# A change to a kernel

A Trainium2 kernel in raw Bass. Each change is traced through the code before it is run; then its result is given, and at the end why.

## The inputs

From the reference program:

~~~python
kernel_name = 'mk_adj_seq_d4_adj_r2_c84df9'
~~~

The reference program's inputs, by name, type and shape:

~~~text
x: float32 [8, 1024, 256]
adj: float32 [8, 1024, 1024]
L0_gnn_fc_w: float32 [256, 256]
L0_gnn_fc_b: float32 [256]
L0_gnn_q_w: float32 [1, 256]
L0_gnn_q_b: float32 [1]
L0_gnn_k_w: float32 [1, 256]
L0_gnn_k_b: float32 [1]
L1_gnn_Wq: float32 [256, 256]
L1_gnn_bq: float32 [256]
L1_gnn_Wk: float32 [256, 256]
L1_gnn_bk: float32 [256]
L1_gnn_Wc: float32 [256, 256]
L1_gnn_gamma: float32 [256]
L1_gnn_beta: float32 [256]
L2_gnn_Wq: float32 [256, 256]
L2_gnn_bq: float32 [256]
L2_gnn_Wk: float32 [256, 256]
L2_gnn_bk: float32 [256]
L2_gnn_Wv: float32 [256, 256]
L2_gnn_bv: float32 [256]
L2_gnn_Wo: float32 [256, 256]
L2_gnn_bo: float32 [256]
L2_gnn_gamma: float32 [256]
L2_gnn_beta: float32 [256]
L3_gnn_Wq: float32 [256, 256]
L3_gnn_bq: float32 [256]
L3_gnn_Wk: float32 [256, 256]
L3_gnn_bk: float32 [256]
L3_gnn_Wv: float32 [256, 256]
L3_gnn_bv: float32 [256]
L3_gnn_Wo: float32 [256, 256]
L3_gnn_bo: float32 [256]
L3_gnn_g1: float32 [256]
L3_gnn_b1: float32 [256]
L3_gnn_g2: float32 [256]
L3_gnn_b2: float32 [256]
L3_gnn_Wf1: float32 [256, 1024]
L3_gnn_bf1: float32 [1024]
L3_gnn_Wf2: float32 [1024, 256]
L3_gnn_bf2: float32 [256]
~~~

## The kernel

This version passes the check below. Parts that the changes do not touch are left out, as marked.

~~~python
from contextlib import ExitStack
import concourse.bass as bass
from concourse import mybir
F32 = mybir.dt.float32
BF16 = mybir.dt.bfloat16
ACT = mybir.ActivationFunctionType
ALU = mybir.AluOpType
AX = mybir.AxisListType
P = 128
N = 1024
D = 256
T = N // P
C = D // P
HALF = 512
H = 8
DK = D // H
FF = 4 * D
F = FF // P
AUG = 3 * DK + 1
LAG = 3
RING = 4
POOL_TILES = (0, 2, 3, 5, 7)
DVE_TILES = tuple(t for t in range(T) if t not in POOL_TILES)
EARLY_EXPS = (1, 2, 5, 6)
EARLY_MASKS = (3, 4, 6, 7)
EPS = 1e-5
AUG_DMAS = 6
AUG_COUNT = 16 * 2 * AUG_DMAS
LOWEST = -3.0e38
LINEAR = [
    ("y1_t", range(4), "AD"), ("q1", range(4), "AD"), ("v1", range(4), "AD"),
    ("y2_t", range(2), "AD"), ("q2.0", range(1), "D"), ("k2.0", range(1), "D"),
# ... lines 33 to 40 left out
PART_UNITS = [(0, 0, 0), (0, 1, 0), (0, 0, 1), (0, 1, 1), (1, 0, 0), (1, 0, 1), (1, 1, 0), (1, 1, 1)]
UPPER = ("proj0", "q2.1", "k2.1", "v2", "q3.1", "k3.1", "v3")
UNITS = [(name, i, owners[i % len(owners)]) for name, units, owners in LINEAR for i in units]
PLACE = {(name, i): at for at, (name, i, _) in enumerate(UNITS)}
N_LIN = len(UNITS)
N_ACT = sum(o == "A" for _, _, o in UNITS)
N_DVE = N_LIN - N_ACT
LIN_BANKS = 4
def bank_of(name, i):
    return PLACE[(name, i)] % LIN_BANKS + (LIN_BANKS if name in UPPER else 0)
CONSTS = 8
NORM_ORDER = [(0, 0, 0), (0, 1, 0), (0, 2, 0), (0, 0, 1), (0, 1, 1), (0, 3, 0), (0, 2, 1), (0, 3, 1),
              *((1, i, 1) for i in range(4))]
SCALED_AFTER = {(1, 0): 0, (2, 0): 1, (0, 1): 2, (2, 1): 3}
NORMS = T + len(NORM_ORDER)
DVE_STEPS = 127
DVE_STEPS_START = 10
def emptied_before(name, i):
    at = PLACE[(name, i)]
    a = sum(o == "A" for _, _, o in UNITS[:at])
    return a, at - a
def build(nc, a, out):
    B = out.shape[0]
    with ExitStack() as ctx:
        def sb(name, shape, dt=F32):
            return ctx.enter_context(nc.sbuf_tensor(name, shape, dt))
        def sem(name):
            return ctx.enter_context(nc.semaphore(name))
        ps = ctx.enter_context(nc.psum_tensor("ps", [P, 8, HALF], F32))
        flat = ps[:, :, :].rearrange("p b n -> p (b n)")
        x_in = sb("x_in", [P, T, D])
        y = sb("y", [P, T, D])
        y_t = sb("y_t", [P, C, N])
        o_t = y_t
        values = sb("values", [P, T, D])
        x_hat = values
        mask = sb("mask", [P, T, N])
        sums_t = sb("sums_t", [P, C, N])
        region_q = sb("region_q", [P, 4096])
        region_k = sb("region_k", [P, 4096])
        region_p = sb("region_p", [P, 4096])
        q_aug = region_q[:, :].bitcast(BF16).rearrange("p (h n) -> p h n", h=H)
        k_aug = region_k[:, :].bitcast(BF16).rearrange("p (h n) -> p h n", h=H)
        probs = region_p[:, :].rearrange("p (r n) -> p r n", r=RING)
        parts = [region_p[:, 0:2 * N].bitcast(BF16).rearrange("p (s n) -> p s n", s=4),
                 sums_t[:, :, :].rearrange("p c n -> p (c n)").bitcast(BF16).rearrange("p (s n) -> p s n", s=4)]
# ... lines 87 to 89 left out
        q_t = region_q[:, 0:C * N].rearrange("p (c n) -> p c n", c=C)
        scores = region_p[:, 0:3 * N].rearrange("p (r n) -> p r n", r=3)
        x_t = region_q[:, 0:C * N].rearrange("p (c n) -> p c n", c=C)
        slack = sums_t
        probs_t = region_k[:, 0:2 * N].rearrange("p (r t q) -> p r t q", r=2, t=T)
        hidden = [region_q[:, :].rearrange("p (f n) -> p f n", f=4),
                  region_k[:, :].rearrange("p (f n) -> p f n", f=4)]
        fcw = region_q[:, 0:C * D].rearrange("p (c n) -> p c n", c=C)
        bias_rep = region_q[:, 1024:1024 + 3 * C * P].rearrange("p (s c n) -> p s c n", s=3, c=C)
        v_head = [sb(f"v_head{i}", [P, T, 2 * DK]) for i in range(2)]
        o_raw = [sb(f"o_raw{i}", [P, HALF]) for i in range(2)]
        row_max = [sb(f"row_max{i}", [P, T]) for i in range(2)]
        row_max_bf = [sb(f"row_max_bf{i}", [P, T], BF16) for i in range(2)]
        max_rows = [sb(f"max_rows{i}", [T, P], BF16) for i in range(2)]
        w = {n: sb(f"w_{n}", [P, C, D + (n == "fc")]) for n in
             ("fc", "q1", "k1", "c1", "q2", "k2", "v2", "o2", "q3", "k3", "v3", "o3")}
        wf1 = sb("wf1", [P, C, FF])
        wf2 = sb("wf2", [P, F, D])
        rows = {n: sb(f"r_{n}", [P, D]) for n in
# ... lines 109 to 124 left out
        ones = sb("ones", [P, P])
# ... lines 126 to 149 left out
        const_made = sem("const_made")
# ... lines 151 to 160 left out
        act_emptied = sem("act_emptied")
# ... lines 162 to 183 left out
        max_done = sem("max_done")
        max_cast = sem("max_cast")
        rows_done = sem("rows_done")
        rows_taken = sem("rows_taken")
        max_row_in = [sem(f"max_row_in{i}") for i in range(2)]
        st_done = sem("st_done")
        exp_done = sem("exp_done")
        masked_dve = sem("masked_dve")
        masked_pool = sem("masked_pool")
        v_ready = sem("v_ready")
        pv_done = sem("pv_done")
        o_out = sem("o_out")
        o_moved = [sem(f"o_moved{i}") for i in range(2)]
        inverted = sem("inverted")
        o_normal = sem("o_normal")
        residual = sem("residual")
        passed = sem("passed")
        stats_ready = sem("stats_ready")
        var_ready = sem("var_ready")
# ... lines 203 to 206 left out
        shifted = sem("shifted")
        normal = sem("normal")
        ff2_done = sem("ff2_done")
        ff2_emptied = sem("ff2_emptied")
        stored = sem("stored")
        per_graph = [(x_loaded, 16), (ones_loaded, 16), (lin_done, PLACE[("x_t", 0)]),
                     (act_emptied, emptied_before("x_t", 0)[0]), (x_biased, 1), (dve_emptied, N_DVE),
                     (dve_step, DVE_STEPS - DVE_STEPS_START), (hi_ready, 8 * C), (nat_done, 2 * H * T),
                     (max_done, 2 * H * T), (st_done, 2 * H * 2 * T), (exp_done, 2 * H * 2 * T),
                     (masked_dve, 2 * H * len(DVE_TILES)), (masked_pool, 2 * H * len(POOL_TILES)),
                     (pv_done, 2 * H * T), (o_normal, 6), (inverted, 4), (residual, 3), (ff2_done, 4), (ff2_emptied, 4), (stored, 64)]
        per_graph += [(s, 32) for s in mask_loaded] + [(s, AUG_COUNT) for s in aug_loaded]
        per_graph += [(s, 16 * H) for s in max_row_in] + [(s, 64 * H) for s in o_moved]
        per_graph += [(s, T) for s in (pen_ready, mask_used, s_done, slack_done, leaky_done, t_dve, y_ready, g_ready,
                                       e_ready, g3_ready)]
        per_graph += [(s, 2 * T) for s in (s_ready, p_ready, t_done, t_act, av_done, av_taken, normal)]
        per_graph += [(s, 2 * H) for s in (max_cast, rows_done, rows_taken, v_ready, o_out)]
        per_graph += [(normal_y, 4), (scaled, 4), (shifted, 4), (power_done, len(NORM_ORDER))]
        per_graph += [(s, NORMS) for s in (stats_ready, var_ready, rstd_ready)]
        def norm_count(b, layer, i, k):
            return b * NORMS + T + NORM_ORDER.index((layer, i, k)) + 1
        def att(b, layer, h, per, c):
            pair, k = h
            return (b * (2 * H) + pair * 2) * per + (layer * H + k) * per + c
        FIRST = (0, 0)
        def ahead(head, n=1):
            pair, k = head
            return pair, k + n
        def rows_moved(b, layer, h, i):
            return att(b, layer, h, 32, -32 * i)
        def max_rows_in(b, layer, h, i):
            return att(b, layer, h, 8, -8 * i)
        def number(head):
            pair, k = head
            return pair * 2 + k
        def times(b, per):
            return b[0] * per + b[1] * per if isinstance(b, tuple) else b * per
        def wait_lin(eng, b, name, i):
            eng.wait_ge(lin_done, times(b, N_LIN) + PLACE[(name, i)] + 1)
        def wait_emptied(eng, b, name, i):
            na, nd = emptied_before(name, i)
            if UNITS[PLACE[(name, i)]][2] == "A":
                eng.wait_ge(act_emptied, times(b, N_ACT) + na + 1)
            else:
                eng.wait_ge(dve_emptied, times(b, N_DVE) + nd + 1)
        def wait_all_emptied(eng, b, name, n):
            na, nd = emptied_before(name, n - 1)
            last_a = UNITS[PLACE[(name, n - 1)]][2] == "A"
            eng.wait_ge(act_emptied, times(b, N_ACT) + na + last_a)
            eng.wait_ge(dve_emptied, times(b, N_DVE) + nd + (not last_a))
        setup_dmas, weight_dmas = [], []
        block = ctx.enter_context(nc.Block())
        @block.sync
        def _(sp):
            def load(dst, src, first=False):
                sp.dma_start(dst, src).then_inc(setup_in if first else weights_in, 16)
                (setup_dmas if first else weight_dmas).append(1)
            def tiled(name):
                return a[name].rearrange("(c p) n -> p c n", p=P)
            def load_row(key, name, first=False):
                load(rows[key][:, :], a[name].rearrange("(a n) -> a n", a=1).broadcast_to([P, D]), first)
            def load_x(at):
                sp.dma_start(x_in[:, :, :], a["x"][at].rearrange("(t p) d -> p t d", p=P)).then_inc(x_loaded, 16)
            def load_adjacency(at, t):
                sp.dma_start(mask[:, t, :], a["adj"][at, t * P:(t + 1) * P, :]).then_inc(mask_loaded[t], 16)
            load(fcw, tiled("L0_gnn_fc_w"), True)
            for key, name in (("q_w", "L0_gnn_q_w"), ("k_w", "L0_gnn_k_w"), ("fc_b", "L0_gnn_fc_b"),
# ... lines 274 to 298 left out
            load(bf1[:, :], a["L3_gnn_bf1_columns"])
            sp.wait_ge(const_made, CONSTS)
            def graph(b, last):
                for t in range(T):
# ... lines 303 to 307 left out
                for layer in range(2):
                    def max_row(h):
                        if h >= 2:
                            sp.wait_ge(max_row_in[h % 2], max_rows_in(b, layer, (0, h), h % 2))
                            sp.sem_inc(passed, 1)
                        sp.wait_ge(rows_taken, att(b, layer, (0, h), 1, 1))
                        sp.dma_start(q_aug[AUG - 1:AUG, h, :], max_rows[h % 2][:, :]).then_inc(max_row_in[h % 2], 16)
                    for g in range(C):
                        wait_emptied(sp, b, "k" + "23"[layer] + "." + str(g), 1)
                        q_high, q_low, k_high, k_low = (parts[g][:, s, :] for s in range(4))
                        for j in range(4):
                            for aug, stack in ((q_aug, (q_high, q_low, q_high)), (k_aug, (k_high, k_high, k_low))):
                                for r, part in enumerate(stack):
                                    sp.dma_start(aug[r * DK:(r + 1) * DK, 4 * g + j, :],
                                                 part[j * DK:(j + 1) * DK, :]).then_inc(aug_loaded[4 * g + j], 16)
                            if (g, j) == (1, 0):
                                max_row(0)
# ... lines 325 to 350 left out
        def _(pe):
# ... lines 352 to 371 left out
            def turn(name, i, group):
                bank = free_bank(name, i)
                for j in range(4):
                    t = 4 * (i // 2) + j
                    last = nc.tensor.transpose(ps[:, bank, j * P:(j + 1) * P],
                                               group[:, t, (i % 2) * P:(i % 2 + 1) * P], ident[:, :])
                last.then_inc(lin_done, 1)
            def free_bank(name, i):
                bank = bank_of(name, i)
                for before, j, _ in reversed(UNITS[:PLACE[(name, i)]]):
                    if bank_of(before, j) == bank:
                        wait_emptied(pe, graph[0], before, j)
                        return bank
                pe.wait_ge(act_emptied, times(graph[0], N_ACT))
                pe.wait_ge(dve_emptied, times(graph[0], N_DVE))
                return bank
            def nodes_by(name, i, lhs, rhs, tiles):
                bank = 4 + i if name == "ff2" else free_bank(name, i)
                for j in range(2):
                    t = 2 * i + j
                    for c in range(tiles):
                        last = nc.tensor.matmul(ps[:, bank, j * D:(j + 1) * D], lhs(c, t), rhs[:, c, :],
                                                start=(c == 0), stop=(c == tiles - 1))
                last.then_inc(ff2_done if name == "ff2" else lin_done, 1)
            def features_by(name, i, weight, half, m):
                bank = free_bank(name, i)
                for c in range(C):
                    last = nc.tensor.matmul(ps[:, bank, :], weight[:, c, m * P:(m + 1) * P],
                                            y_t[:, c, half * HALF:(half + 1) * HALF],
                                            start=(c == 0), stop=(c == C - 1))
                last.then_inc(lin_done, 1)
            def output_products(b, layer, name):
                def product(i, j, c):
                    return nc.tensor.matmul(ps[:, bank_of(name, i), j * D:(j + 1) * D], y_tile(c, 2 * i + j),
                                            w[name][:, c, :], start=(c == 0), stop=(c == C - 1))
# ... lines 407 to 416 left out
            def y_tile(c, t):
                return y_t[:, c, t * P:(t + 1) * P]
            def attend(b, layer, t):
# ... lines 420 to 429 left out
                if t > 0:
# ... lines 431 to 438 left out
                    last.then_inc(av_done, 1)
            def head(b, layer, h, i, scores_two_ahead, first=False):
                for t in range(T):
                    rows_now = t == 2 and (scores_two_ahead or i == 0)
                    if rows_now:
                        pe.wait_ge(exp_done, att(b, layer, h, 2 * T, 2 * t))
                        rows_of_maxima(b, layer, ahead(h), 1 - i)
                    if scores_two_ahead:
                        scores_for_maximum(b, layer, ahead(h, 2), t)
                    if t == 0:
                        pe.wait_ge(max_row_in[i], max_rows_in(b, layer, ahead(h, 2), i))
                    for c in range(2):
                        if c == 1 and rows_now:
                            pe.wait_ge(rows_taken, att(b, layer, ahead(h), 1, 1))
                        if c == 1 and first and t == 0:
                            pe.wait_ge(rows_taken, att(b, layer, h, 1, 1))
                        pe.wait_ge(exp_done, att(b, layer, h, 2 * T, 2 * t + c - 1))
                        for m in range(2):
                            last = nc.tensor.matmul(ps[64 * m:64 * m + 64, 4 + c, :],
                                                    k_aug[0:AUG, number(h), t * P + 64 * m:t * P + 64 * m + 64],
                                                    q_aug[0:AUG, number(h), c * HALF:(c + 1) * HALF],
                                                    start=True, stop=True)
                        last.then_inc(st_done, 1)
                    if t >= LAG:
                        with_values(b, layer, h, i, t - LAG)
                    elif not first:
                        with_values(b, layer, ahead(h, -1), 1 - i, T - LAG + t)
            def scores_for_maximum(b, layer, h, t, wait=True):
                if wait:
                    pe.wait_ge(max_done, att(b, layer, h, T, t - 1))
                for c in range(2):
                    for m in range(2):
                        last = nc.tensor.matmul(ps[64 * m:64 * m + 64, 2 * (t % 2) + c, :],
                                                q_aug[0:AUG - 1, number(h), t * P + 64 * m:t * P + 64 * m + 64],
                                                k_aug[0:AUG - 1, number(h), c * HALF:(c + 1) * HALF],
                                                start=True, stop=True)
                last.then_inc(nat_done, 1)
            def rows_of_maxima(b, layer, h, i):
                pe.wait_ge(max_cast, att(b, layer, h, 1, 1))
                nc.tensor.transpose(ps[0:T, 5, 0:P // 2].bitcast(BF16), row_max_bf[i][:, :],
                                    ident_bf[:, :]).then_inc(rows_done, 1)
            def with_values(b, layer, h, i, t):
                if t in DVE_TILES:
                    pe.wait_ge(masked_dve, att(b, layer, h, len(DVE_TILES), DVE_TILES.index(t) + 1))
                else:
                    pe.wait_ge(masked_pool, att(b, layer, h, len(POOL_TILES), POOL_TILES.index(t) + 1))
                if t == 0:
                    pe.wait_ge(v_ready, att(b, layer, h, 1, 1))
                    pe.wait_ge(o_out, att(b, layer, h, 1, -1))
                for c in range(2):
                    last = nc.tensor.matmul(ps[64 * c:64 * c + 64, 6 + i, :], v_head[i][:, t, :],
                                            probs[:, t % RING, c * HALF:(c + 1) * HALF],
                                            start=(t == 0), stop=(t == T - 1))
                last.then_inc(pv_done, 1)
            def head_loaded(b, layer, h):
                pe.wait_ge(aug_loaded[h], b * AUG_COUNT + 16 * AUG_DMAS * (layer + 1))
            def heads(b, layer, v):
                head_loaded(b, layer, 0)
                for t in range(T):
                    scores_for_maximum(b, layer, FIRST, t, t >= 2)
# ... lines 499 to 522 left out
            def next_keys(b):
                graph[0] = b
                pe.wait_ge(x_loaded, b * 16 + 32)
                for i in range(4):
                    turn("x_t", i, x_in)
                wait_all_emptied(pe, b, "x_t", 4)
                for i in range(2):
                    bank = free_bank("key0", i)
                    for c in range(C):
                        last = nc.tensor.matmul(ps[:, bank, :], key_w[:, c, :], x_t[:, c, i * HALF:(i + 1) * HALF],
                                                start=(c == 0), stop=(c == C - 1))
                    last.then_inc(lin_done, 1)
            def next_values(b):
                for t in range(T):
                    bank = free_bank("proj0", t)
                    for c in range(C):
                        last = nc.tensor.matmul(ps[:, bank, 0:D + 1], x_t[:, c, t * P:(t + 1) * P], w["fc"][:, c, :],
                                                start=(c == 0), stop=(c == C - 1))
                    last.then_inc(lin_done, 1)
# ... lines 542 to 632 left out
        def _(act):
            def empty_copy(b, name, i, dst):
                wait_lin(act, b, name, i)
                nc.scalar.copy(dst, ps[:, bank_of(name, i), :]).then_inc(act_emptied, 1)
            def empty(b, name, i, dst, func=ACT.Identity, bias=0.0, scale=1.0):
                wait_lin(act, b, name, i)
                nc.scalar.activation(dst, ps[:, bank_of(name, i), :], func, bias=bias,
                                     scale=scale).then_inc(act_emptied, 1)
            def empty_turn(b, name, half):
                dst = y_t[:, 0, half * HALF:(half + 1) * HALF]
                if name == "y2_t":
                    empty_copy(b, name, 2 * half, dst)
                else:
                    k = {"y3_t": "1", "h_t": "2"}[name]
                    empty(b, name, 2 * half, dst, bias=cols["b" + k][:, 0:1], scale=cols["g" + k][:, 0:1])
            def copy_probs(b, layer, t):
                base = b * 2 * T + layer * T
                act.wait_ge(t_done, base + t + 1)
                act.wait_ge(av_done, base + (t - 1 if t >= 2 else 0))
                n = 1 if layer else 2
                nc.scalar.copy(probs_t[:, t % 2, 0:4 * n, :].rearrange("p t q -> p (t q)"),
                               flat[:, 4 * HALF:(4 + n) * HALF]).then_inc(t_act, 1)
            def adjacency_exp(b, t):
                if t >= 2:
                    act.wait_ge(g3_ready, b * T + t - 1)
                nc.scalar.activation(mask_exp[:, t % 2, :], mask[:, t, :], ACT.Exp, bias=minus_ones[:, 0:1],
                                     scale=2.0).then_inc(e_ready, 1)
            def head(b, layer, h, i, first=False, final=False, exps=()):
                for t in range(T):
                    if t == 2 and not final:
                        take_rows(b, layer, ahead(h), 1 - i)
                    for c in range(2):
                        act.wait_ge(st_done, att(b, layer, h, 2 * T, 2 * t + c + 1))
                        if c == 0:
                            act.wait_ge(pv_done, att(b, layer, h, T, t - RING + 1))
                        nc.scalar.activation(probs[:, t % RING, c * HALF:(c + 1) * HALF], ps[:, 4 + c, :], ACT.Exp,
                                             scale=DK ** -0.5).then_inc(exp_done, 1)
                    if t == LAG and not first:
                        take_sums(b, layer, ahead(h, -1), 1 - i)
                    if t in exps:
                        adjacency_exp(b, exps.index(t))
            def take_rows(b, layer, h, i):
                act.wait_ge(rows_done, att(b, layer, h, 1, 1))
                act.wait_ge(max_row_in[i], max_rows_in(b, layer, h, i))
                nc.scalar.copy(max_rows[i][:, :], ps[0:T, 5, 0:P // 2].bitcast(BF16)).then_inc(rows_taken, 1)
            def take_sums(b, layer, h, i):
                act.wait_ge(pv_done, att(b, layer, h, T, T))
                act.wait_ge(o_moved[i], rows_moved(b, layer, h, i))
                nc.scalar.copy(o_raw[i][:, :], ps[:, 6 + i, :]).then_inc(o_out, 1)
            act.wait_ge(const_made, CONSTS)
            def slack_of(b, t):
                act.wait_ge(s_ready, times(b, 2 * T) + t + 1)
                nc.scalar.activation(slack[:, t % 2, :], scores[:, t % 3, :], ACT.Identity,
                                     bias=slack_q[:, t:t + 1], scale=0.01).then_inc(slack_done, 1)
            def exp_of(b, t):
                act.wait_ge(leaky_done, times(b, T) + t + 1)
                nc.scalar.activation(scores[:, t % 3, :], scores[:, t % 3, :], ACT.Exp,
                                     bias=neg_top[:, t:t + 1], accum_out=denom[:, t:t + 1]).then_inc(p_ready, 1)
            def layer0_start(b):
                for t in range(2):
                    slack_of(b, t)
                exp_of(b, 0)
                slack_of(b, 2)
            def layer0(b):
                for t in range(T):
                    copy_probs(b, 0, t)
                    if t + 1 < T:
                        exp_of(b, t + 1)
                    if t + 3 < T:
                        slack_of(b, t + 3)
            def next_keys(b):
                for i in range(4):
                    empty_copy(b, "x_t", i, x_t[:, i % 2, i // 2 * HALF:(i // 2 + 1) * HALF])
                for i in range(2):
                    empty(b, "key0", i, key_row[:, i * HALF:(i + 1) * HALF], bias=qk_const[:, 1:2])
            def next_values(b, tiles):
                for t in tiles:
                    wait_lin(act, b, "proj0", t)
                    bank = bank_of("proj0", t)
                    nc.scalar.copy(values0[:, t, :], ps[:, bank, 0:D])
                    nc.scalar.activation(q_n[:, t:t + 1], ps[:, bank, D:D + 1], ACT.Identity,
                                         bias=qk_const[:, 0:1]).then_inc(act_emptied, 1)
            def whole(b, final):
                layer0(b)
# ... lines 717 to 722 left out
                for t in range(T + 1):
                    if t < T:
                        act.wait_ge(s_ready, b * 2 * T + T + t + 1)
                        s = scores[:, t % 3, :]
                        nc.scalar.activation(s, s, ACT.Exp, bias=neg_top[:, t:t + 1], scale=D ** -0.5,
# ... lines 728 to 730 left out
                for layer in range(2):
                    n = "23"[layer]
                    if layer == 0:
                        empty_turn(b, "y2_t", 0)
                    for u, (g, q_or_k, half) in enumerate(PART_UNITS):
                        if u == 2:
                            empty_turn(b, "y" + n + "_t", 1)
                        name = "qk"[q_or_k] + n
                        wait_lin(act, b, f"{name}.{g}", half)
                        nc.scalar.activation(parts[g][:, 2 * q_or_k, half * HALF:(half + 1) * HALF],
                                             ps[:, bank_of(f"{name}.{g}", half), :], ACT.Identity,
                                             bias=cols["b" + name][:, g:g + 1]).then_inc(hi_ready, 1)
                    for i in range(4):
                        empty_copy(b, "v" + n, i, values[:, 2 * i:2 * i + 2, :].rearrange("p t d -> p (t d)"))
                    take_rows(b, layer, FIRST, 0)
                    for h in range(2):
                        head(b, layer, (0, h), h, h == 0)
                    with act.Fori(1, H // 2 - 1) as pair:
                        for i in range(2):
                            head(b, layer, (pair, i), i)
                    for h in range(H - 2, H):
                        head(b, layer, (0, h), h % 2, final=h == H - 1,
                             exps=EARLY_EXPS if layer == 0 and h == H - 1 else ())
# ... lines 754 to 759 left out
                    for place, (at, i, k) in enumerate(NORM_ORDER):
                        if at == layer:
                            act.wait_ge(rstd_ready, norm_count(b, layer, i, k))
                            for t in (2 * i, 2 * i + 1):
                                last = nc.scalar.activation((y, x_hat)[k][:, t, :], y[:, t, :], ACT.Identity,
# ... lines 765 to 782 left out
            next_values(0, range(T))
            wait_emptied(act, 0, "proj0", T - 1)
            act.sem_inc(act_emptied, N_ACT - emptied_before("proj0", T - 1)[0] - 1)
            layer0_start(1)
            act.wait_ge(weights_in, 16 * len(weight_dmas))
            act.wait_ge(folded, C + 3)
            with act.Fori(1, B) as b:
                whole(b, False)
            whole(B, True)
        @block.vector
        def _(dve):
# ... lines 794 to 797 left out
            def then(ins):
                steps[0] += 1
                ins.then_inc(dve_step, 1)
                dve.wait_ge(dve_step, body[0] * DVE_STEPS + steps[0])
            def row(name, n):
                return rows[name][:, :].rearrange("p (a d) -> p a d", a=1).broadcast_to([P, n, D])
            def unit(name, i):
                wait_lin(dve, graph[0], name, i)
                return ps[:, bank_of(name, i), :]
            def empty_turn(name, half):
                dst = y_t[:, 1, half * HALF:(half + 1) * HALF]
                if name == "y2_t":
                    nc.vector.tensor_copy(dst, unit(name, 2 * half + 1)).then_inc(dve_emptied, 1)
                else:
                    k = {"y3_t": "1", "h_t": "2"}[name]
                    nc.vector.tensor_scalar(dst, unit(name, 2 * half + 1), cols["g" + k][:, 1:2],
                                            cols["b" + k][:, 1:2], ALU.mult, ALU.add).then_inc(dve_emptied, 1)
            def copy_probs(b, t):
                base = b * 2 * T + T
                dve.wait_ge(t_done, base + t + 1)
                dve.wait_ge(av_done, base + (t - 1 if t >= 2 else 0))
                nc.vector.tensor_copy(probs_t[:, t % 2, 4:8, :].rearrange("p t q -> p (t q)"), ps[:, 5, :])\
                  .then_inc(t_dve, 1)
            def variances(tiles, negate=False):
                for t in tiles:
                    last = nc.vector.bn_stats(stats[:, t, :], y[:, t, :])
# ... lines 824 to 833 left out
                nc.vector.tensor_scalar(var_eps[:, tiles[0]:tiles[-1] + 1], mean_var[:, tiles[0]:tiles[-1] + 1, 1],
                                        EPS, None, ALU.add).then_inc(var_ready, 1)
            def normalize(tiles, dst, behind):
                dve.wait_ge(rstd_ready, graph[0] * NORMS + norms[0] - behind + 1)
                for t in tiles:
                    last = nc.vector.tensor_scalar(dst[:, t, :], y[:, t, :], mean_var[:, t, 0:1], rstd[:, t:t + 1],
                                                   ALU.subtract, ALU.mult)
                then(last)
            def heads_moved(b, layer, g):
                for i in range(2):
                    dve.wait_ge(o_moved[i], rows_moved(b, layer, (0, 4 * g + 4 + i), i))
            def invert_sums(g, cut):
                return nc.vector.reciprocal(sums_t[:, g, cut], sums_t[:, g, cut])
            def make_mask3(b, t):
                dve.wait_ge(e_ready, b * T + t + 1)
                if t in DVE_TILES:
                    dve.wait_ge(masked_dve, att(b, 0, (0, H - 1), len(DVE_TILES), DVE_TILES.index(t) + 1))
                else:
                    dve.wait_ge(masked_pool, att(b, 0, (0, H - 1), len(POOL_TILES), POOL_TILES.index(t) + 1))
                nc.vector.scalar_tensor_tensor(mask[:, t, :], mask[:, t, :], 1.0 / 3.0, mask_exp[:, t % 2, :],
                                               ALU.add, ALU.mult).then_inc(g3_ready, 1)
            def head(b, layer, h, i, maxima_two_ahead, spare=None):
                for t in range(T):
                    if maxima_two_ahead:
                        maximum(b, layer, ahead(h, 2), i, t)
                    if t in DVE_TILES:
                        dve.wait_ge(exp_done, att(b, layer, h, 2 * T, 2 * t + 2))
                        p = probs[:, t % RING, :]
                        nc.vector.tensor_tensor(p, p, mask[:, t, :], ALU.mult).then_inc(masked_dve, 1)
                    if spare is not None:
                        spare(t)
                if maxima_two_ahead:
                    cast_maxima(b, layer, ahead(h, 2), i)
            def maximum(b, layer, h, i, t):
                dve.wait_ge(nat_done, att(b, layer, h, T, t + 1))
                nc.vector.tensor_reduce(row_max[i][:, t:t + 1], flat[:, (t % 2) * N:(t % 2 + 1) * N], AX.X, ALU.max)\
                  .then_inc(max_done, 1)
            def cast_maxima(b, layer, h, i):
                dve.wait_ge(max_done, att(b, layer, h, T, T))
                nc.vector.tensor_copy(row_max_bf[i][:, :], row_max[i][:, :]).then_inc(max_cast, 1)
            nc.vector.memset(ones[:, :], 1.0).then_inc(setup_dve, 1)
            nc.vector.memset(minus_one[:, :], -1.0).then_inc(const_made, 1)
            for i in range(2):
                last = nc.vector.memset(v_head[i][:, :, :], 1.0)
            last.then_inc(const_made, 1)
            nc.vector.memset(minus_ones[:, :], -1.0).then_inc(const_made, 1)
            nc.vector.memset(minus_half[:, :], -0.5).then_inc(const_made, 1)
            dve.wait_ge(setup_dve, 1)
            dve.wait_ge(setup_in, 16 * len(setup_dmas))
            for i, key in enumerate(("fc_b", "bv2", "bv3")):
                for c in range(C):
                    nc.vector.tensor_scalar(bias_rep[:, i, c, :], ones[:, :], cols[key][:, c:c + 1], None, ALU.mult)\
                      .then_inc(setup_dve, 1)
            dve.wait_ge(setup_mm, 1)
# ... lines 888 to 894 left out
            for i, key in enumerate(("bo2", "bo3")):
                nc.vector.tensor_tensor(rows[key][:, :], rows[key][:, :], ps[:, 4 + i, 0:D], ALU.add)\
                  .then_inc(const_made, 1)
            dve.wait_ge(const_made, CONSTS)
            def masked_top(b, t):
                s = scores[:, t % 3, :]
                dve.wait_ge(pen_ready, times(b, T) + t + 1)
                dve.sem_inc(passed, 1)
                then(nc.vector.tensor_tensor_reduce(s, s, key_row[:, :], 1.0, LOWEST, ALU.add, ALU.max,
                                                    top[:, t:t + 1]))
                then(nc.vector.tensor_scalar(top2[:, t:t + 1], top[:, t:t + 1], q_n[:, t:t + 1], None, ALU.add))
                then(nc.vector.scalar_tensor_tensor(top[:, t:t + 1], top2[:, t:t + 1], 0.01, top2[:, t:t + 1],
                                                    ALU.mult, ALU.max))
                nc.vector.tensor_scalar(neg_top[:, t:t + 1], top[:, t:t + 1], -1.0, None, ALU.mult)\
                  .then_inc(s_ready, 1)
            def leaky(b, t):
                s = scores[:, t % 3, :]
                dve.wait_ge(slack_done, times(b, T) + t + 1)
                nc.vector.scalar_tensor_tensor(s, s, q_n[:, t:t + 1], slack[:, t % 2, :], ALU.add, ALU.max)\
                  .then_inc(leaky_done, 1)
# ... lines 915 to 929 left out
            def start(b, before):
                wait_all_emptied(dve, before, "proj0", T)
                then(nc.vector.tensor_scalar(slack_q[:, :], q_n[:, :], 0.01, None, ALU.mult))
                masked_top(b, 0)
                masked_top(b, 1)
                leaky(b, 0)
                masked_top(b, 2)
# ... lines 937 to 1018 left out
                    def invert_quarter(t):
                        if t % 2:
                            quarter = invert_sums(0, slice(t // 2 * D, (t // 2 + 1) * D))
                            if t == T - 1:
                                then(quarter)
                    def make_early_mask(t):
                        if t in EARLY_MASKS:
                            make_mask3(b, EARLY_MASKS.index(t))
# ... lines 1027 to 1067 left out
            assert steps[0] == DVE_STEPS, steps[0]
            dve.wait_ge(weights_in, 16 * len(weight_dmas))
            for f in range(C):
                nc.vector.tensor_scalar(bk1_rep[:, f, :], ones[:, :], cols["bk1"][:, f:f + 1], None, ALU.mult)\
# ... lines 1072 to 1083 left out
        def _(pool):
            for s, per in per_graph:
                pool.sem_inc(s, per)
            nc.gpsimd.memset(ident[:, :], 0.0).then_inc(ident_made, 1)
            nc.gpsimd.memset(ident_bf[:, :], 0.0).then_inc(ident_made, 1)
            pool.wait_ge(ident_made, 2)
            for m in (ident, ident_bf):
                nc.gpsimd.affine_select(out=m[:, :], in_=m[:, :], compare_op=ALU.not_equal, fill=1.0, base=0,
                                        pattern=[[-1, P]], channel_multiplier=1).then_inc(const_made, 1)
            def copy_values(b, layer, h, i):
                pool.wait_ge(pv_done, att(b, layer, h, T, -T))
                pool.sem_inc(passed, 1)
                nc.gpsimd.tensor_copy(v_head[i][:, :, 0:DK], values[:, :, bass.ds(number(h) * DK, DK)]).then_inc(v_ready, 1)
            def head(b, layer, h, i, last=False):
                for t in POOL_TILES:
                    pool.wait_ge(exp_done, att(b, layer, h, 2 * T, 2 * t + 2))
                    p = probs[:, t % RING, :]
                    nc.gpsimd.tensor_tensor(p, p, mask[:, t, :], ALU.mult).then_inc(masked_pool, 1)
                    if t == POOL_TILES[1] and not last:
                        copy_values(b, layer, ahead(h), 1 - i)
            pool.wait_ge(const_made, CONSTS)
            norms = [0]
            def inverse_deviation(b, tiles):
                norms[0] += 1
                pool.wait_ge(var_ready, b * NORMS + norms[0])
                cut = slice(tiles[0], tiles[-1] + 1)
                power = nc.gpsimd.tensor_tensor(rstd[:, cut], var_eps[:, cut], minus_half[:, cut], ALU.pow)
                if norms[0] <= T:
                    power.then_inc(rstd_ready, 1)
                else:
                    power.then_inc(power_done, 1)
                    pool.wait_ge(power_done, b * len(NORM_ORDER) + norms[0] - T)
                    nc.gpsimd.tensor_tensor(shift[:, cut], neg_mean[:, cut], rstd[:, cut], ALU.mult)\
                      .then_inc(rstd_ready, 1)
            def penalties(b, tiles):
                for t in tiles:
                    pool.wait_ge(mask_loaded[t], times(b, 32) + 16)
                    if t >= 3:
                        pool.wait_ge(t_done, times(b, 2 * T) + t - 2)
                    elif t == 0:
                        pool.wait_ge(pv_done, times(b, 2 * H * T))
                    pool.sem_inc(passed, 1)
                    nc.gpsimd.tensor_scalar(scores[:, t % 3, :], mask[:, t, :], -1.0, 1e9, ALU.add, ALU.mult)\
                      .then_inc(pen_ready, 1)
            def add_bias(b, before):
                wait_lin(pool, before, "x_t", 3)
                nc.gpsimd.tensor_tensor(x_in[:, :, :], x_in[:, :, :],
                                        rows["fc_b"][:, :].rearrange("p (a d) -> p a d", a=1)
                                        .broadcast_to([P, T, D]), ALU.add).then_inc(x_biased, 1)
            def whole(b, final):
                norms[0] = 0
                penalties(b, range(3, T))
                for t in range(T):
                    inverse_deviation(b, range(t, t + 1))
                for layer in range(2):
                    wait_all_emptied(pool, b, ("v2", "v3")[layer], 4)
                    copy_values(b, layer, FIRST, 0)
                    nc.gpsimd.tensor_tensor(y[:, :, :], y[:, :, :],
                                            rows[("bo2", "bo3")[layer]][:, :].rearrange("p (a d) -> p a d", a=1)
                                            .broadcast_to([P, T, D]), ALU.add).then_inc(residual, 1)
                    if layer == 0:
                        pool.wait_ge(g_ready, b * T + T)
                    for h in range(2):
                        head(b, layer, (0, h), h)
                    with pool.Fori(1, H // 2 - 1) as pair:
                        for i in range(2):
                            head(b, layer, (pair, i), i)
                    for h in range(H - 2, H):
                        head(b, layer, (0, h), h % 2, h == H - 1)
                    for half in range(2):
                        pool.wait_ge(inverted, b * 4 + layer * 2 + half + 1)
                        cut = slice(half * HALF, (half + 1) * HALF)
                        nc.gpsimd.tensor_tensor(o_t[:, 1, cut], o_t[:, 1, cut], sums_t[:, 1, cut], ALU.mult)\
                          .then_inc(o_normal, 1)
                    for at, i, k in NORM_ORDER:
                        if at == layer:
                            inverse_deviation(b, range(2 * i, 2 * i + 2))
                            if layer == 0 and (i, k) in SCALED_AFTER:
                                u = SCALED_AFTER[(i, k)]
                                part = y[:, 2 * u:2 * u + 2, :]
                                pool.wait_ge(scaled, b * 4 + u + 1)
                                nc.gpsimd.tensor_tensor(part, part,
                                                        rows["beta2"][:, :].rearrange("p (a d) -> p a d", a=1)
                                                        .broadcast_to([P, 2, D]), ALU.add).then_inc(shifted, 1)
                pool.wait_ge(normal, b * 2 * T + 2 * T)
                nc.gpsimd.tensor_tensor(y[:, :, :], y[:, :, :],
                                        rows["bf2"][:, :].rearrange("p (a d) -> p a d", a=1)
                                        .broadcast_to([P, T, D]), ALU.add).then_inc(residual, 1)
                if not final:
                    penalties((b, 1), range(3))
                    add_bias((b, 1), b)
            penalties(1, range(3))
            add_bias(1, 0)
            pool.wait_ge(weights_in, 16 * len(weight_dmas))
            with pool.Fori(1, B) as b:
                whole(b, False)
            whole(B, True)
LAYOUTS = {"L0_fc_wT": "L0_gnn_fc_w", "L2_WqT": "L2_gnn_Wq", "L2_WkT": "L2_gnn_Wk", "L2_WvT": "L2_gnn_Wv",
           "L2_WoT": "L2_gnn_Wo", "L1_WqT": "L1_gnn_Wq", "L1_WkT": "L1_gnn_Wk"}
COLUMNS = ("L0_gnn_q_w", "L0_gnn_k_w", "L0_gnn_fc_b", "L1_gnn_bq", "L1_gnn_bk", "L2_gnn_bq", "L2_gnn_bk", "L2_gnn_bv",
           "L3_gnn_bq", "L3_gnn_bk", "L3_gnn_bv", "L3_gnn_g1", "L3_gnn_b1", "L3_gnn_g2", "L3_gnn_b2", "L3_gnn_bf1")
UNUSED = ("L1_gnn_Wq", "L1_gnn_Wk", "L2_gnn_Wq", "L2_gnn_Wk", "L2_gnn_Wv", "L2_gnn_Wo", *(n for n in COLUMNS if n != "L0_gnn_fc_b"))
def kernel(**inputs):
# ... lines 1187 to 1198 left out
    aps = {name: nc.dram_tensor(f"in_{name}", x.shape, mybir.dt.from_np(x.dtype), kind="ExternalInput").ap()
           for name, x in arrays.items()}
    shape = arrays["x"].shape
    result = nc.dram_tensor("result", shape, F32, kind="ExternalOutput").ap()
# ... lines 1203 to 1206 left out
~~~

## The check

Each version is built for the chip and then run in the instruction-level simulator with its race detector on. The run must end, and the outputs must be finite and agree with the reference within bounds. A version can fail by a data race, a semaphore race, a deadlock, NaN or inf, wrong values, a read of memory that it has not written, or a refusal by the build. The simulator fills memory that was never written with NaN and refuses most reads of bytes that still belong to an earlier tile. The race detector takes semaphore waits and drains, with what follows from them, as order. Queue order serves between TensorE's matmuls and transposes, except in the row-tile case below; on another engine it does not order a compute instruction's write after an earlier compute instruction's read, whatever the distance. It also counts as data races, when nothing orders them, two engines on one PSUM bank and 32-partition quadrant, reads included; two matmuls from different row tiles of one tiling mode into one bank and quadrant; and two Pool instructions in which different Q7 cores both read or both write the same 16 partitions, the cores being counted from each operand's start partition. A wait on an engine's compute instruction covers its earlier compute instructions. Most reads of SBUF or PSUM bytes last written under another tensor's name are refused, padding included.

## Change 1, to the kernel above

~~~diff
--- before.py
+++ after.py
@@ -19,8 +19,14 @@
 AUG = 3 * DK + 1
 LAG = 3
 RING = 4
-POOL_TILES = (0, 2, 3, 5, 7)
-DVE_TILES = tuple(t for t in range(T) if t not in POOL_TILES)
+POOL_TILES = {h: (0, 2, 3, 5, 7) for h in range(H - 2)}
+POOL_TILES[H - 2] = (1, 3, 5, 7)
+POOL_TILES[H - 1] = (1, 3, 5)
+DVE_TILES = {h: tuple(t for t in range(T) if t not in POOL_TILES[h]) for h in range(H)}
+POOL_MASKS = sum(len(POOL_TILES[h]) for h in range(H))
+DVE_MASKS = sum(len(DVE_TILES[h]) for h in range(H))
+def masks_before(tiles, h, t):
+    return sum(len(tiles[g]) for g in range(h)) + tiles[h].index(t)
 EARLY_EXPS = (1, 2, 5, 6)
 EARLY_MASKS = (3, 4, 6, 7)
 EPS = 1e-5
@@ -48,7 +54,7 @@
 LIN_BANKS = 4
 def bank_of(name, i):
     return PLACE[(name, i)] % LIN_BANKS + (LIN_BANKS if name in UPPER else 0)
-CONSTS = 8
+CONSTS = 7
 NORM_ORDER = [(0, 0, 0), (0, 1, 0), (0, 2, 0), (0, 0, 1), (0, 1, 1), (0, 3, 0), (0, 2, 1), (0, 3, 1),
               *((1, i, 1) for i in range(4))]
 SCALED_AFTER = {(1, 0): 0, (2, 0): 1, (0, 1): 2, (2, 1): 3}
@@ -72,8 +78,10 @@
         y = sb("y", [P, T, D])
         y_t = sb("y_t", [P, C, N])
         o_t = y_t
-        values = sb("values", [P, T, D])
+        shelf = sb("shelf", [P, T * H * 2 * DK])
+        values = shelf[:, 0:T * D].rearrange("p (t d) -> p t d", t=T)
         x_hat = values
+        head_values = shelf[:, :].rearrange("p (n k) -> p n k", n=T * H)
         mask = sb("mask", [P, T, N])
         sums_t = sb("sums_t", [P, C, N])
         region_q = sb("region_q", [P, 4096])
@@ -96,7 +104,6 @@
                   region_k[:, :].rearrange("p (f n) -> p f n", f=4)]
         fcw = region_q[:, 0:C * D].rearrange("p (c n) -> p c n", c=C)
         bias_rep = region_q[:, 1024:1024 + 3 * C * P].rearrange("p (s c n) -> p s c n", s=3, c=C)
-        v_head = [sb(f"v_head{i}", [P, T, 2 * DK]) for i in range(2)]
         o_raw = [sb(f"o_raw{i}", [P, HALF]) for i in range(2)]
         row_max = [sb(f"row_max{i}", [P, T]) for i in range(2)]
         row_max_bf = [sb(f"row_max_bf{i}", [P, T], BF16) for i in range(2)]
@@ -190,7 +197,6 @@
         exp_done = sem("exp_done")
         masked_dve = sem("masked_dve")
         masked_pool = sem("masked_pool")
-        v_ready = sem("v_ready")
         pv_done = sem("pv_done")
         o_out = sem("o_out")
         o_moved = [sem(f"o_moved{i}") for i in range(2)]
@@ -213,14 +219,14 @@
                      (act_emptied, emptied_before("x_t", 0)[0]), (x_biased, 1), (dve_emptied, N_DVE),
                      (dve_step, DVE_STEPS - DVE_STEPS_START), (hi_ready, 8 * C), (nat_done, 2 * H * T),
                      (max_done, 2 * H * T), (st_done, 2 * H * 2 * T), (exp_done, 2 * H * 2 * T),
-                     (masked_dve, 2 * H * len(DVE_TILES)), (masked_pool, 2 * H * len(POOL_TILES)),
+                     (masked_dve, 2 * DVE_MASKS), (masked_pool, 2 * POOL_MASKS),
                      (pv_done, 2 * H * T), (o_normal, 6), (inverted, 4), (residual, 3), (ff2_done, 4), (ff2_emptied, 4), (stored, 64)]
         per_graph += [(s, 32) for s in mask_loaded] + [(s, AUG_COUNT) for s in aug_loaded]
         per_graph += [(s, 16 * H) for s in max_row_in] + [(s, 64 * H) for s in o_moved]
         per_graph += [(s, T) for s in (pen_ready, mask_used, s_done, slack_done, leaky_done, t_dve, y_ready, g_ready,
                                        e_ready, g3_ready)]
         per_graph += [(s, 2 * T) for s in (s_ready, p_ready, t_done, t_act, av_done, av_taken, normal)]
-        per_graph += [(s, 2 * H) for s in (max_cast, rows_done, rows_taken, v_ready, o_out)]
+        per_graph += [(s, 2 * H) for s in (max_cast, rows_done, rows_taken, o_out)]
         per_graph += [(normal_y, 4), (scaled, 4), (shifted, 4), (power_done, len(NORM_ORDER))]
         per_graph += [(s, NORMS) for s in (stats_ready, var_ready, rstd_ready)]
         def norm_count(b, layer, i, k):
@@ -239,6 +245,11 @@
         def number(head):
             pair, k = head
             return pair * 2 + k
+        def wait_masked(eng, b, layer, h, t):
+            if t in DVE_TILES[h]:
+                eng.wait_ge(masked_dve, (b * 2 + layer) * DVE_MASKS + masks_before(DVE_TILES, h, t) + 1)
+            else:
+                eng.wait_ge(masked_pool, (b * 2 + layer) * POOL_MASKS + masks_before(POOL_TILES, h, t) + 1)
         def times(b, per):
             return b[0] * per + b[1] * per if isinstance(b, tuple) else b * per
         def wait_lin(eng, b, name, i):
@@ -478,15 +489,13 @@
                 nc.tensor.transpose(ps[0:T, 5, 0:P // 2].bitcast(BF16), row_max_bf[i][:, :],
                                     ident_bf[:, :]).then_inc(rows_done, 1)
             def with_values(b, layer, h, i, t):
-                if t in DVE_TILES:
-                    pe.wait_ge(masked_dve, att(b, layer, h, len(DVE_TILES), DVE_TILES.index(t) + 1))
-                else:
-                    pe.wait_ge(masked_pool, att(b, layer, h, len(POOL_TILES), POOL_TILES.index(t) + 1))
+                wait_masked(pe, b, layer, number(h), t)
                 if t == 0:
-                    pe.wait_ge(v_ready, att(b, layer, h, 1, 1))
                     pe.wait_ge(o_out, att(b, layer, h, 1, -1))
+                at = (t * H + number(h)) * 2 * DK
+                values_and_one = shelf[:, at:at + 2 * DK]
                 for c in range(2):
-                    last = nc.tensor.matmul(ps[64 * c:64 * c + 64, 6 + i, :], v_head[i][:, t, :],
+                    last = nc.tensor.matmul(ps[64 * c:64 * c + 64, 6 + i, :], values_and_one,
                                             probs[:, t % RING, c * HALF:(c + 1) * HALF],
                                             start=(t == 0), stop=(t == T - 1))
                 last.then_inc(pv_done, 1)
@@ -740,8 +749,14 @@
                         nc.scalar.activation(parts[g][:, 2 * q_or_k, half * HALF:(half + 1) * HALF],
                                              ps[:, bank_of(f"{name}.{g}", half), :], ACT.Identity,
                                              bias=cols["b" + name][:, g:g + 1]).then_inc(hi_ready, 1)
+                    wait_lin(act, b, "v" + n, 0)
+                    nc.scalar.activation(head_values[:, :, DK:2 * DK], head_values[:, :, DK:2 * DK], ACT.Identity,
+                                         bias=1.0, scale=0.0)
                     for i in range(4):
-                        empty_copy(b, "v" + n, i, values[:, 2 * i:2 * i + 2, :].rearrange("p t d -> p (t d)"))
+                        wait_lin(act, b, "v" + n, i)
+                        nc.scalar.copy(head_values[:, 2 * H * i:2 * H * (i + 1), 0:DK],
+                                       ps[:, bank_of("v" + n, i), :].rearrange("p (n k) -> p n k", n=2 * H))\
+                          .then_inc(act_emptied, 1)
                     take_rows(b, layer, FIRST, 0)
                     for h in range(2):
                         head(b, layer, (0, h), h, h == 0)
@@ -846,17 +861,14 @@
                 return nc.vector.reciprocal(sums_t[:, g, cut], sums_t[:, g, cut])
             def make_mask3(b, t):
                 dve.wait_ge(e_ready, b * T + t + 1)
-                if t in DVE_TILES:
-                    dve.wait_ge(masked_dve, att(b, 0, (0, H - 1), len(DVE_TILES), DVE_TILES.index(t) + 1))
-                else:
-                    dve.wait_ge(masked_pool, att(b, 0, (0, H - 1), len(POOL_TILES), POOL_TILES.index(t) + 1))
+                wait_masked(dve, b, 0, H - 1, t)
                 nc.vector.scalar_tensor_tensor(mask[:, t, :], mask[:, t, :], 1.0 / 3.0, mask_exp[:, t % 2, :],
                                                ALU.add, ALU.mult).then_inc(g3_ready, 1)
             def head(b, layer, h, i, maxima_two_ahead, spare=None):
                 for t in range(T):
                     if maxima_two_ahead:
                         maximum(b, layer, ahead(h, 2), i, t)
-                    if t in DVE_TILES:
+                    if t in DVE_TILES[h[1]]:
                         dve.wait_ge(exp_done, att(b, layer, h, 2 * T, 2 * t + 2))
                         p = probs[:, t % RING, :]
                         nc.vector.tensor_tensor(p, p, mask[:, t, :], ALU.mult).then_inc(masked_dve, 1)
@@ -873,9 +885,6 @@
                 nc.vector.tensor_copy(row_max_bf[i][:, :], row_max[i][:, :]).then_inc(max_cast, 1)
             nc.vector.memset(ones[:, :], 1.0).then_inc(setup_dve, 1)
             nc.vector.memset(minus_one[:, :], -1.0).then_inc(const_made, 1)
-            for i in range(2):
-                last = nc.vector.memset(v_head[i][:, :, :], 1.0)
-            last.then_inc(const_made, 1)
             nc.vector.memset(minus_ones[:, :], -1.0).then_inc(const_made, 1)
             nc.vector.memset(minus_half[:, :], -0.5).then_inc(const_made, 1)
             dve.wait_ge(setup_dve, 1)
@@ -1090,17 +1099,11 @@
             for m in (ident, ident_bf):
                 nc.gpsimd.affine_select(out=m[:, :], in_=m[:, :], compare_op=ALU.not_equal, fill=1.0, base=0,
                                         pattern=[[-1, P]], channel_multiplier=1).then_inc(const_made, 1)
-            def copy_values(b, layer, h, i):
-                pool.wait_ge(pv_done, att(b, layer, h, T, -T))
-                pool.sem_inc(passed, 1)
-                nc.gpsimd.tensor_copy(v_head[i][:, :, 0:DK], values[:, :, bass.ds(number(h) * DK, DK)]).then_inc(v_ready, 1)
-            def head(b, layer, h, i, last=False):
-                for t in POOL_TILES:
+            def head(b, layer, h):
+                for t in POOL_TILES[h[1]]:
                     pool.wait_ge(exp_done, att(b, layer, h, 2 * T, 2 * t + 2))
                     p = probs[:, t % RING, :]
                     nc.gpsimd.tensor_tensor(p, p, mask[:, t, :], ALU.mult).then_inc(masked_pool, 1)
-                    if t == POOL_TILES[1] and not last:
-                        copy_values(b, layer, ahead(h), 1 - i)
             pool.wait_ge(const_made, CONSTS)
             norms = [0]
             def inverse_deviation(b, tiles):
@@ -1137,19 +1140,18 @@
                     inverse_deviation(b, range(t, t + 1))
                 for layer in range(2):
                     wait_all_emptied(pool, b, ("v2", "v3")[layer], 4)
-                    copy_values(b, layer, FIRST, 0)
                     nc.gpsimd.tensor_tensor(y[:, :, :], y[:, :, :],
                                             rows[("bo2", "bo3")[layer]][:, :].rearrange("p (a d) -> p a d", a=1)
                                             .broadcast_to([P, T, D]), ALU.add).then_inc(residual, 1)
                     if layer == 0:
                         pool.wait_ge(g_ready, b * T + T)
                     for h in range(2):
-                        head(b, layer, (0, h), h)
+                        head(b, layer, (0, h))
                     with pool.Fori(1, H // 2 - 1) as pair:
                         for i in range(2):
-                            head(b, layer, (pair, i), i)
+                            head(b, layer, (pair, i))
                     for h in range(H - 2, H):
-                        head(b, layer, (0, h), h % 2, h == H - 1)
+                        head(b, layer, (0, h))
                     for half in range(2):
                         pool.wait_ge(inverted, b * 4 + layer * 2 + half + 1)
                         cut = slice(half * HALF, (half + 1) * HALF)
~~~

### Trace

1. The diff, hunk by hunk.
   - `POOL_TILES` and `DVE_TILES` become per-head dicts. `POOL_MASKS`, `DVE_MASKS` and `masks_before` are new.
   - `CONSTS` goes from 8 to 7.
   - `values` becomes the first `T * D` columns of a new SBUF tensor `shelf`, `[P, T * H * 2 * DK]`. `head_values` views all of it.
   - The two `v_head` tensors and the semaphore `v_ready` go.
   - `per_graph` takes the new mask totals, and `wait_masked` is new.
   - PE `with_values`: the mask wait changes, the `v_ready` wait goes, and weights come from `shelf`.
   - ACT `whole`: an in-place activation is to make the ones, and the v copies go strided into `head_values`.
   - DVE: `make_mask3` and `head` use the new tables, and the `v_head` memsets go.
   - Pool: `copy_values` and its calls go, and `head` loses two arguments.

2. Mask counts. Heads 0 to 5 give Pool 5 tiles each, head 6 gives 4 and head 7 gives 3, so POOL_MASKS = 37. DVE has 3 x 6 + 4 + 5 = 27, and 64 in all is 8 x 8. At b = 1, layer 0, head 0, t = 0 the target is 2 x 37 + 0 + 1 = 75. The start value is `(masked_pool, 2 * POOL_MASKS)` = 74, so the first Pool mask meets it. Head 3, t = 1 is a DVE tile: 54 + 9 + 0 + 1 = 64, the tenth DVE mask. Head 7, t = 7 is DVE: 54 + 22 + 4 + 1 = 81 = 54 + 27, the last of the layer. Layer 1 starts at 3 x 27 = 81. The counts agree.

3. Do the producers pick the same tiles inside `Fori`? Pool and DVE index with `h[1]`. For `(pair, i)` this is 0 or 1, whose tuple `(0, 2, 3, 5, 7)` is also that of heads 2 to 5. The last two heads are `(0, 6)` and `(0, 7)`, so `h[1]` is the real number. Both sides agree.

4. PE calls `wait_masked(pe, b, layer, number(h), t)`, and `DVE_TILES[h]` and `range(h)` need a Python integer. If PE looped over pairs with a register, this would fail in Python at build. The calls are in the left-out part of `heads`, so whether PE's heads are unrolled is not shown, and the slice `shelf[:, at:at + 2 * DK]` does not settle it. This stays open and carries no weight as a finding.

5. Constants. Increments of `const_made` are `minus_one`, `minus_ones`, `minus_half`, two for `bo2`/`bo3`, and two `affine_select`: 7. `CONSTS = 7` matches, with the `v_head` memset gone.

6. Early masks. Could the new owners at head 7 deadlock? `make_mask3` for tile 0 runs at spare(3) and waits for the first DVE mask of head 7, issued at t = 0. Tile 1 at spare(4) waits for Pool's first mask, which needs only `exp_done` of tile 1. Tiles 2 and 3 run at spare(6) and spare(7), after DVE's tile 2 and Pool's tile 3. ACT's `adjacency_exp` for index 2 comes after tile 5 and needs one `g3_ready`, from spare(3). No cycle forms.

7. Layout. Unit i of v has 512 columns, tiles 2i and 2i+1 of 256 each. `n=2 * H` cuts them into 16 groups of 32, written to groups 16i to 16i+15, that is n = t * 8 + head. PE reads at `(t * H + number(h)) * 64`; t = 7, head 7 gives 4032 to 4096, the end of `shelf`. Layout and bounds agree. The matmul has 64 stationary columns of fp32 from SBUF, and its output at partition 0 or 64 is as before. ACT reading PSUM and writing SBUF is legal by the Trainium skill's PSUM page.

8. The removed `v_ready` wait. Who now orders ACT's v copies before PE's read? At head 0, t = 0 the mask belongs to Pool, and `pool.wait_ge(exp_done, ...)` precedes it. That exponential is issued on ACT after the copies, and a wait on an engine's compute instruction covers its earlier compute instructions. PE's wait on `masked_pool` therefore reaches the copies. This also covers the ones activation, which has no increment of its own. The removed `pv_done` wait protected `v_head` slot reuse, and there is no ring left to protect.

9. Overwrites of `shelf`. `x_hat` is written by ACT after layer 0's heads, into the first 2048 columns, over layer 0's head values. The rest of `whole` there is partly left out, but the norms depend on the outputs of those heads. In layer 1 the ones activation comes after `wait_lin(act, b, "v3", 0)`, whose PE product comes after the PE transposes that make `y_t`. No unordered pair appears in the printed lines.

10. The new activation: `nc.scalar.activation(head_values[:, :, DK:2 * DK], head_values[:, :, DK:2 * DK], ACT.Identity, bias=1.0, scale=0.0)`. Who wrote its input before graph 1, layer 0? `shelf` has 8 x 8 x 64 = 4096 columns. `values` and `x_hat` reach only columns 0 to 2047, which are groups 0 to 31. Groups 32 to 63 lie in columns 2048 to 4095. `shelf` and `head_values` are new names, so an unchanged left-out line can reach the tensor only through `values` or a view of it, and that is bounded at 2048.

11. Do the v copies write the upper half first? They come after the activation in the ACT program, and they write `0:DK` of each group, never `DK:2 * DK`. The old source of the ones, `nc.vector.memset(v_head[i][:, :, :], 1.0)`, is deleted and nothing replaces it for `shelf`. So at the first trip columns 2048 + 32 to 2048 + 63, up to 4064 to 4095, are read without ever having been written.

12. Does scale 0 make the old contents harmless? The Trainium skill's ScalarE page gives the input stage as `x' = fma(x, scale, bias)`, so the operand is still read. The simulator's fill is NaN, and NaN x 0 + 1 is NaN. The special-value handling comes after the affine and would not restore 1. If the read were let through, NaN would enter the row sums for tiles t = 4 to 7 of every head. Each head sums over all eight tiles, so the reciprocal and the outputs would be NaN. This follows on every schedule.

13. Space. `shelf` takes 16384 bytes per partition in place of 8192 for `values` and 2 x 2048 for `v_head`, a growth of 4096. The printed large tensors (`x_in`, `y`, `y_t`, `shelf`, `mask`, `sums_t`, three regions) come to 128 KiB. `o_raw`, the twelve weights and `wf1`/`wf2` add about 44 KiB. The allocations at lines 109 to 149 are left out, so the total against about 208 KiB cannot be formed.

14. Weighing. The counts, constants, layout and orderings close on the printed lines. PE's loop form and the space total stay unseen. The certain fault is the first ones activation reading the upper half of `shelf` before any write to it. It is met in graph 1, layer 0, before any head consumes values. The forecast is a read of never-written memory; NaN is the same fault's later face, should the report name the value rather than the read.

Verdict before the run: it reads memory that it has not written, or goes out of bounds (chance of passing: 4 in 100).

### Result

The version read memory that it had not written, or went out of bounds.

~~~text
RuntimeError: Attempt to read data for sbuf tensor shelf (id: 9) accessed memory that's partially uninitialized
~~~

## Trying a fix

Steps 10 and 11 found this: `shelf` in the message is the tensor behind `head_values`, whose columns 32 to 63 of each group are the activation's input. A repair can give that write a source already written; `ones`, set before `const_made` reaches 7, serves.

~~~diff
--- before.py
+++ after.py
@@ -751,6 +751,6 @@
                                              bias=cols["b" + name][:, g:g + 1]).then_inc(hi_ready, 1)
                     wait_lin(act, b, "v" + n, 0)
-                    nc.scalar.activation(head_values[:, :, DK:2 * DK], head_values[:, :, DK:2 * DK], ACT.Identity,
-                                         bias=1.0, scale=0.0)
+                    nc.scalar.copy(head_values[:, :, DK:2 * DK],
+                                   ones[:, 0:DK].rearrange("p (a k) -> p a k", a=1).broadcast_to([P, T * H, DK]))
                     for i in range(4):
                         wait_lin(act, b, "v" + n, i)
~~~

The copy reads 32 columns of `ones` repeated 64 times, so no byte of `shelf` is read before its write, and no count or space changes. `ones` has to keep its value, which printed lines support. The main risk is hidden: at `v3` unit 0 the write spans all of `shelf`, and a left-out reader of `x_hat` may not be ordered before it. A pass is likelier than not. Chance of passing: 77 in 100.

The patched version passed the check.

The pass confirms that the in-place read was the fault and that no further one stops the check; the patched version was not run on a chip. The patch cures it: `shelf` is no longer an input of the instruction that writes the ones, no wait is added, and the per-head split and the strided copies stay. No left-out `x_hat` reader raised the race that the forecast feared. A DVE memset of the upper half of `shelf` where the `v_head` memsets stood, with `CONSTS` back at 8 and the in-place activation kept, should also give that activation a written input; it was not run. The memset alone would not do, since the lower half, which `values` and `x_hat` overwrite, still needs its ones.

## Why change 1 failed

The rule comes from the simulator: it refuses most reads of SBUF bytes never written, and this activation's scale 0 does not excuse the read. A fill like this one must therefore not take its own unwritten destination as an input. Before the change, `nc.vector.memset(v_head[i][:, :, :], 1.0)` made the ones without reading anything.

On a chip, the ScalarE page gives `x' = fma(x, scale, bias)`. Finite leftovers yield 1, while NaN or infinity times 0 yields NaN, which would enter the row sums. The failing version was not run on a chip, so harm depends on the leftovers.

The trace in hindsight. Steps 10 and 11 decided it, and step 12 rightly declined to let scale 0 excuse the read. A false phrase, in step 4: "The calls are in the left-out part of `heads`". The call of `wait_masked` is printed in `with_values`, and `with_values` is called in PE's printed `head`. The loop that calls `head`, and the calls for the last head's final `LAG` tiles, which no printed line makes, are left out. Step 13 counts lines 109 to 149 as left out, but the allocation of `ones` is printed between lines 124 and 126. The build doubt of step 4 and the space doubt of step 13 are settled, since the failing version reached a simulated read and the patched version passed with `shelf` at its full size. Steps such as 3, 4, 6, 9, 10 and 13 touched left-out lines; for steps 3 and 6 these are DVE's calls of `head`. The NaN outcome of step 12 was not run.

To carry over. To check when a fill is made by an operation that reads its own destination, even with a scale of 0 as in this float32 activation: that every byte of its input is written before the first read, especially where the new tensor is larger than the view older code fills.
